# Pool-queue ordering around the indirect row scatters and gathers of the expert path in a fused two-layer attention and MoE kernel

A Trainium2 kernel in raw Bass, reviewed for correctness before it was run.

## The reference

~~~python
import numpy as np
import jax
import jax.numpy as jnp
def _softmax(x, axis=-1):
    return jax.nn.softmax(x, axis=axis)
def _gelu(x):
    return jax.nn.gelu(x, approximate=True)
def _silu(x):
    return jax.nn.silu(x)
def _sigmoid(x):
    return jax.nn.sigmoid(x)
def _layernorm(x, axis=-1, eps=1e-05):
    m = jnp.mean(x, axis=axis, keepdims=True)
    v = jnp.var(x, axis=axis, keepdims=True)
    return (x - m) / jnp.sqrt(v + eps)
def _scatter_add(tgt, idx, src, axis=0):
    return tgt.at[idx].add(src)
def _segment_sum(src, seg, n):
    return jax.ops.segment_sum(src, seg, n)
kernel_name = 'mk_prb_d2_jaxref_r8_318fe0'
def setup_inputs(seed: int=0):
    np.random.seed(seed)
    _w = jnp.asarray
    def _L0_attn_setup():
        import jax, jax.numpy as jnp
        import numpy as np
        HEADS = 4
        DIM_HEAD = 32
        EPS = 1e-05
        key = jax.random.key(seed)
        ks = jax.random.split(key, 6)
        b, n, dim = (8, 512, 128)
        hidden = HEADS * DIM_HEAD
        x = jax.random.normal(ks[0], (b, n, dim), dtype=jnp.float32)
        gamma = jnp.ones((1, 1, dim), dtype=jnp.float32)
        beta = jnp.zeros((1, 1, dim), dtype=jnp.float32)
        w_qkv = jax.random.normal(ks[1], (dim, hidden * 3), dtype=jnp.float32) / np.sqrt(dim)
        w_out = jax.random.normal(ks[2], (hidden, dim), dtype=jnp.float32) / np.sqrt(hidden)
        b_out = jnp.zeros((dim,), dtype=jnp.float32)
        return {'x': x, 'gamma': gamma, 'beta': beta, 'w_qkv': w_qkv, 'w_out': w_out, 'b_out': b_out}
    _L0_attn_in = _L0_attn_setup()
    def _L0_ffn_setup():
        import jax, jax.numpy as jnp
        import numpy as np
        DIM = 128
        HIDDEN = 256
        N_EXPERTS = 8
        TOP_K = 2
        EPS = 1e-06
        def rms_norm(x, scale, eps=EPS):
            ms = jnp.mean(jnp.square(x.astype(jnp.float32)), axis=-1, keepdims=True)
            s = scale.astype(jnp.float32) * jax.lax.rsqrt(ms + eps)
            return x * s.astype(x.dtype)
        def moe_linear(xf, ids, W):
            E = W.shape[0]
            out = jnp.zeros((xf.shape[0], W.shape[1]), dtype=xf.dtype)
            for e in range(E):
                out = out + jnp.where((ids == e)[:, None], xf @ W[e].T, 0.0)
            return out
        key = jax.random.key(seed)
        k1, k2, k3, k4 = jax.random.split(key, 4)
        x = jax.random.normal(k1, (4, 512, DIM), dtype=jnp.float32)
        norm_scale = jnp.ones((DIM,), dtype=jnp.float32)
        w_router = jax.random.normal(k2, (N_EXPERTS, DIM), dtype=jnp.float32) / np.sqrt(DIM)
        lim_up = np.sqrt(6.0 / (DIM + 2 * HIDDEN))
        w_up = jax.random.uniform(k3, (N_EXPERTS, 2 * HIDDEN, DIM), dtype=jnp.float32, minval=-lim_up, maxval=lim_up)
        lim_dn = np.sqrt(6.0 / (HIDDEN + DIM))
        w_down = jax.random.uniform(k4, (N_EXPERTS, DIM, HIDDEN), dtype=jnp.float32, minval=-lim_dn, maxval=lim_dn)
        return {'x': x, 'norm_scale': norm_scale, 'w_router': w_router, 'w_up': w_up, 'w_down': w_down}
    _L0_ffn_in = _L0_ffn_setup()
    def _L1_attn_setup():
        import math
        import jax, jax.numpy as jnp
        import numpy as np
        HEADS = 16
        DIM_HEAD = 64
        NUM_NULL_KV = 2
        ATTN_SCALE = 8.0
        LN_EPS = 1e-05
        def _alibi_slopes(heads):
            start = 2.0 ** (-2.0 ** (-(math.log2(heads) - 3.0)))
            return np.array([start * start ** i for i in range(heads)], dtype=np.float32)
        def _l2norm(t):
            return t / jnp.maximum(jnp.linalg.norm(t, axis=-1, keepdims=True), 1e-12)
        key = jax.random.key(seed)
        ks = jax.random.split(key, 5)
        b, n, dim = (4, 256, 128)
        return {'x': jax.random.normal(ks[0], (b, n, dim), dtype=jnp.float32), 'gamma': jnp.ones((dim,), dtype=jnp.float32), 'w_q': jax.random.normal(ks[1], (dim, HEADS * DIM_HEAD), dtype=jnp.float32) * 0.02, 'w_kv': jax.random.normal(ks[2], (dim, 2 * HEADS * DIM_HEAD), dtype=jnp.float32) * 0.02, 'null_kv': jax.random.normal(ks[3], (HEADS, 2 * NUM_NULL_KV, DIM_HEAD), dtype=jnp.float32), 'q_scale': jnp.ones((DIM_HEAD,), dtype=jnp.float32), 'k_scale': jnp.ones((DIM_HEAD,), dtype=jnp.float32), 'w_out': jax.random.normal(ks[4], (HEADS * DIM_HEAD, dim), dtype=jnp.float32) * 0.02}
    _L1_attn_in = _L1_attn_setup()
    def _L1_ffn_setup():
        import jax, jax.numpy as jnp
        import numpy as np
        N_EXPERTS = 8
        N_GROUP = 4
        TOPK_GROUP = 2
        TOP_K = 2
        HIDDEN = 128
        INTER = 256
        B, S = (1, 128)
        def _grouped_topk(scores):
            T, E = scores.shape
            per_group = E // N_GROUP
            group_scores = scores.reshape(T, N_GROUP, per_group).max(-1)
            _, gidx = jax.lax.top_k(group_scores, TOPK_GROUP)
            gmask = jnp.zeros((T, N_GROUP), scores.dtype).at[jnp.arange(T)[:, None], gidx].set(1.0)
            smask = jnp.repeat(gmask, per_group, axis=1)
            masked = jnp.where(smask > 0, scores, 0.0)
            topk_w, topk_ids = jax.lax.top_k(masked, TOP_K)
            topk_w = topk_w / topk_w.sum(-1, keepdims=True)
            return (topk_ids, topk_w)
        key = jax.random.key(seed)
        k1, k2, k3, k4 = jax.random.split(key, 4)
        return {'hidden_states': jax.random.normal(k1, (B, S, HIDDEN), jnp.float32), 'gate_w': jax.random.normal(k2, (N_EXPERTS, HIDDEN), jnp.float32) * 0.02, 'w13_weight': jax.random.normal(k3, (N_EXPERTS, 2 * INTER, HIDDEN), jnp.float32) * 0.02, 'w2_weight': jax.random.normal(k4, (N_EXPERTS, HIDDEN, INTER), jnp.float32) * 0.02}
    _L1_ffn_in = _L1_ffn_setup()
    _d = {'L0_attn_x': _L0_attn_in['x'], 'L0_attn_gamma': _L0_attn_in['gamma'], 'L0_attn_beta': _L0_attn_in['beta'], 'L0_attn_w_qkv': _L0_attn_in['w_qkv'], 'L0_attn_w_out': _L0_attn_in['w_out'], 'L0_attn_b_out': _L0_attn_in['b_out'], 'L0_ffn_norm_scale': _L0_ffn_in['norm_scale'], 'L0_ffn_w_router': _L0_ffn_in['w_router'], 'L0_ffn_w_up': _L0_ffn_in['w_up'], 'L0_ffn_w_down': _L0_ffn_in['w_down'], 'L1_attn_gamma': _L1_attn_in['gamma'], 'L1_attn_w_q': _L1_attn_in['w_q'], 'L1_attn_w_kv': _L1_attn_in['w_kv'], 'L1_attn_null_kv': _L1_attn_in['null_kv'], 'L1_attn_q_scale': _L1_attn_in['q_scale'], 'L1_attn_k_scale': _L1_attn_in['k_scale'], 'L1_attn_w_out': _L1_attn_in['w_out'], 'L1_ffn_gate_w': _L1_ffn_in['gate_w'], 'L1_ffn_w13_weight': _L1_ffn_in['w13_weight'], 'L1_ffn_w2_weight': _L1_ffn_in['w2_weight']}
    _x0 = _d['L0_attn_x']
    _d['L0_attn_x'] = jax.random.normal(jax.random.fold_in(jax.random.key(seed), 1), (8, 256, 128), dtype=_x0.dtype)
    del _x0
    return _d
def reference(L0_attn_x, L0_attn_gamma, L0_attn_beta, L0_attn_w_qkv, L0_attn_w_out, L0_attn_b_out, L0_ffn_norm_scale, L0_ffn_w_router, L0_ffn_w_up, L0_ffn_w_down, L1_attn_gamma, L1_attn_w_q, L1_attn_w_kv, L1_attn_null_kv, L1_attn_q_scale, L1_attn_k_scale, L1_attn_w_out, L1_ffn_gate_w, L1_ffn_w13_weight, L1_ffn_w2_weight):
    def _L0_attn_ref(x, gamma, beta, w_qkv, w_out, b_out):
        import jax, jax.numpy as jnp
        import numpy as np
        HEADS = 4
        DIM_HEAD = 32
        EPS = 1e-05
        b, n, dim = x.shape
        mean = jnp.mean(x, axis=2, keepdims=True)
        var = jnp.var(x, axis=2, keepdims=True)
        xn = (x - mean) / jnp.sqrt(var + EPS) * gamma + beta
        qkv = jnp.einsum('bnc,ck->bnk', xn, w_qkv)
        q, k, v = jnp.split(qkv, 3, axis=2)
        def to_heads(t):
            return t.reshape(b, n, HEADS, DIM_HEAD)
        q, k, v = (to_heads(q), to_heads(k), to_heads(v))
        q = q * DIM_HEAD ** (-0.5)
        k = jax.nn.softmax(k, axis=1)
        context = jnp.einsum('bnhd,bnhe->bhde', k, v)
        out = jnp.einsum('bhde,bnhd->bnhe', context, q)
        out = out.reshape(b, n, HEADS * DIM_HEAD)
        out = jnp.einsum('bnk,kc->bnc', out, w_out) + b_out
        return out + x
    def _L0_ffn_ref(x, norm_scale, w_router, w_up, w_down):
        import jax, jax.numpy as jnp
        import numpy as np
        DIM = 128
        HIDDEN = 256
        N_EXPERTS = 8
        TOP_K = 2
        EPS = 1e-06
        def rms_norm(x, scale, eps=EPS):
            ms = jnp.mean(jnp.square(x.astype(jnp.float32)), axis=-1, keepdims=True)
            s = scale.astype(jnp.float32) * jax.lax.rsqrt(ms + eps)
            return x * s.astype(x.dtype)
        def moe_linear(xf, ids, W):
            E = W.shape[0]
            out = jnp.zeros((xf.shape[0], W.shape[1]), dtype=xf.dtype)
            for e in range(E):
                out = out + jnp.where((ids == e)[:, None], xf @ W[e].T, 0.0)
            return out
        B, S, D = x.shape
        skip = x
        xn = rms_norm(x, norm_scale)
        scores = (xn @ w_router.T).astype(jnp.float32)
        scores_topk, idx = jax.lax.top_k(scores, TOP_K)
        weights = jax.nn.softmax(scores_topk, axis=-1)
        xf = jnp.broadcast_to(xn[..., None, :], (B, S, TOP_K, D)).reshape(-1, D)
        ids = idx.reshape(-1)
        up = moe_linear(xf, ids, w_up)
        u, gate = jnp.split(up, 2, axis=-1)
        h = u * jax.nn.silu(gate)
        down = moe_linear(h, ids, w_down)
        down = down.reshape(B, S, TOP_K, D)
        out = jnp.sum(down * weights[..., None].astype(down.dtype), axis=-2)
        return out + skip
    def _L1_attn_ref(x, gamma, w_q, w_kv, null_kv, q_scale, k_scale, w_out):
        import math
        import jax, jax.numpy as jnp
        import numpy as np
        HEADS = 16
        DIM_HEAD = 64
        NUM_NULL_KV = 2
        ATTN_SCALE = 8.0
        LN_EPS = 1e-05
        def _alibi_slopes(heads):
            start = 2.0 ** (-2.0 ** (-(math.log2(heads) - 3.0)))
            return np.array([start * start ** i for i in range(heads)], dtype=np.float32)
        def _l2norm(t):
            return t / jnp.maximum(jnp.linalg.norm(t, axis=-1, keepdims=True), 1e-12)
        b, n, dim = x.shape
        mu = jnp.mean(x, axis=-1, keepdims=True)
        var = jnp.mean(jnp.square(x - mu), axis=-1, keepdims=True)
        xn = (x - mu) * jax.lax.rsqrt(var + LN_EPS) * gamma
        q = (xn @ w_q).reshape(b, n, HEADS, DIM_HEAD).transpose(0, 2, 1, 3)
        kv = xn @ w_kv
        k, v = jnp.split(kv, 2, axis=-1)
        k = k.reshape(b, n, HEADS, DIM_HEAD).transpose(0, 2, 1, 3)
        v = v.reshape(b, n, HEADS, DIM_HEAD).transpose(0, 2, 1, 3)
        nkv = null_kv.reshape(HEADS, NUM_NULL_KV, 2, DIM_HEAD)
        nk = jnp.broadcast_to(nkv[:, :, 0][None], (b, HEADS, NUM_NULL_KV, DIM_HEAD))
        nv = jnp.broadcast_to(nkv[:, :, 1][None], (b, HEADS, NUM_NULL_KV, DIM_HEAD))
        k = jnp.concatenate([nk, k], axis=2)
        v = jnp.concatenate([nv, v], axis=2)
        q = _l2norm(q) * q_scale
        k = _l2norm(k) * k_scale
        sim = jnp.einsum('bhid,bhjd->bhij', q, k) * ATTN_SCALE
        j = n + NUM_NULL_KV
        rows = jnp.arange(n)
        cols = jnp.arange(j)
        dist = -jnp.abs(cols[None, :] - (rows[:, None] + NUM_NULL_KV)).astype(sim.dtype)
        slopes = jnp.asarray(_alibi_slopes(HEADS))
        sim = sim + dist[None, None] * slopes[None, :, None, None]
        causal_mask = cols[None, :] > rows[:, None] + NUM_NULL_KV
        neg = -jnp.finfo(sim.dtype).max
        sim = jnp.where(causal_mask[None, None], neg, sim)
        attn = jax.nn.softmax(sim, axis=-1)
        out = jnp.einsum('bhij,bhjd->bhid', attn, v)
        out = out.transpose(0, 2, 1, 3).reshape(b, n, HEADS * DIM_HEAD)
        return out @ w_out
    def _L1_ffn_ref(hidden_states, gate_w, w13_weight, w2_weight):
        import jax, jax.numpy as jnp
        import numpy as np
        N_EXPERTS = 8
        N_GROUP = 4
        TOPK_GROUP = 2
        TOP_K = 2
        HIDDEN = 128
        INTER = 256
        B, S = (1, 128)
        def _grouped_topk(scores):
            T, E = scores.shape
            per_group = E // N_GROUP
            group_scores = scores.reshape(T, N_GROUP, per_group).max(-1)
            _, gidx = jax.lax.top_k(group_scores, TOPK_GROUP)
            gmask = jnp.zeros((T, N_GROUP), scores.dtype).at[jnp.arange(T)[:, None], gidx].set(1.0)
            smask = jnp.repeat(gmask, per_group, axis=1)
            masked = jnp.where(smask > 0, scores, 0.0)
            topk_w, topk_ids = jax.lax.top_k(masked, TOP_K)
            topk_w = topk_w / topk_w.sum(-1, keepdims=True)
            return (topk_ids, topk_w)
        Bm, Sm, H = hidden_states.shape
        x = hidden_states.reshape(-1, H)
        T = x.shape[0]
        scores = jax.nn.softmax(x @ gate_w.T, axis=-1)
        topk_ids, topk_w = _grouped_topk(scores)
        combine = jnp.zeros((T, N_EXPERTS), x.dtype).at[jnp.arange(T)[:, None], topk_ids].add(topk_w)
        gu = jnp.einsum('th,eih->tei', x, w13_weight)
        gate, up = (gu[..., :INTER], gu[..., INTER:])
        act = jax.nn.silu(gate) * up
        act = act * combine[:, :, None]
        out = jnp.einsum('tei,ehi->th', act, w2_weight)
        return out.reshape(Bm, Sm, H)
    x = L0_attn_x
    xn = _layernorm(x, axis=-1)
    x = x + _L0_attn_ref(xn, L0_attn_gamma, L0_attn_beta, L0_attn_w_qkv, L0_attn_w_out, L0_attn_b_out) + _L0_ffn_ref(xn, L0_ffn_norm_scale, L0_ffn_w_router, L0_ffn_w_up, L0_ffn_w_down)
    xn = _layernorm(x, axis=-1)
    x = x + _L1_attn_ref(xn, L1_attn_gamma, L1_attn_w_q, L1_attn_w_kv, L1_attn_null_kv, L1_attn_q_scale, L1_attn_k_scale, L1_attn_w_out) + _L1_ffn_ref(xn, L1_ffn_gate_w, L1_ffn_w13_weight, L1_ffn_w2_weight)
    return x
_drawn_inputs = setup_inputs
def setup_inputs(seed=0):
    import zlib
    import numpy as np
    out = dict(_drawn_inputs(seed))
    spreads = {'L0_attn_gamma': (1.0, 0.6),
     'L0_attn_beta': (0.0, 0.1),
     'L0_attn_b_out': (0.0, 0.1),
     'L0_ffn_norm_scale': (1.0, 0.567),
     'L1_attn_gamma': (1.0, 0.6),
     'L1_attn_q_scale': (1.0, 0.6),
     'L1_attn_k_scale': (1.0, 0.6)}
    factors = {'L1_attn_w_q': 3.581,
     'L1_attn_w_kv': 2.904,
     'L1_attn_null_kv': 3.992,
     'L1_ffn_gate_w': 8.0,
     'L1_ffn_w13_weight': 8.0,
     'L1_ffn_w2_weight': 8.0}
    for name, (base, spread) in spreads.items():
        noise = np.random.default_rng([zlib.crc32(name.encode()), seed]).standard_normal(out[name].shape)
        drawn = base * np.exp(spread * noise) if base else spread * noise
        out[name] = jnp.asarray(drawn.astype(out[name].dtype))
    for name, factor in factors.items():
        out[name] = (out[name] * factor).astype(out[name].dtype)
    return out
~~~

## The kernel before

This version failed with a data race:

~~~text
RaceCondition: Serialization hazard (Pool instruction with Q7 core 4 reading SBUF partitions 64-79 then Pool instruction with Q7 core 0 reading SBUF partitions 64-79): the earlier instruction completes at semaphore $157 >= 512 and engine Pool has only waited for $157 >= 0 when the current instruction issues; two Q7 cores both reading, or both writing, the same 16 SBUF partitions at the same time can corrupt data and hang the Pool engine (seen on trn2 hardware). Make the Pool engine wait for the earlier instruction's completion before it issues the current one.
Earlier instruction:
I-308 :  PL DMACopy out=[dt.float32@sorted_rows_set:[[128, 5120], [1, 128]]] in=[dt.float32@xf_all_set+1920:[[2048, 128], [1, 128]], dt.uint32@pos_set+31:[[32, 128], [1, 1]], R[Pool_last_index_306]] queue=qPoolDynamic mode=Copy oob_is_err=True cce_op=AluOpType.bypass single_packet=False ant_dge_precooked=False  update:S[scattered]+=16
Current instruction:
I-314 :  PL TensorTensor wait:S[nv_in]>=48 out=[dt.float32r@nvbd_set+65536:[[1024, 16], [1, 1024]]] in=[dt.float32@taken_set+65536:[[1024, 16], [1, 1024]], dt.float32@nvbd_set+65536:[[1024, 16], [1, 1024]]] op=AluOpType.subtract  update:S[nv_set]++1
~~~

Parts that the change does not touch are left out, as marked.

~~~python
from contextlib import ExitStack
import numpy as np
import concourse.bass as bass
from concourse import mybir
F32 = mybir.dt.float32
F32R = mybir.dt.float32r
U32 = mybir.dt.uint32
ALU = mybir.AluOpType
ACT = mybir.ActivationFunctionType
AX = mybir.AxisListType
P = 128
B, S, D = 8, 256, 128
T = S // P
TILES = B * T
E = 8
HID = 256
HB = HID // P
H0, DH0 = 4, 32
H1, DH1 = 16, 64
HD1 = H1 * DH1
HP = H1 // 2
NULL = 2
KEYS = NULL + S
SIM_SCALE = 8.0
GROUPS = 4
LN_EPS, RMS_EPS = 1e-5, 1e-6
HALF = 8
STEPS = T * HP
ROUND = STEPS + 6
PIECES = 2 * ROUND
NULL_PARTS = (0, 32, 64)
NULL_ROWS = 96
FAR = 1e38
FMAX = float(np.finfo(np.float32).max)
PAIRS = (2 * TILES + E) // 2
SLOTS = 2 * PAIRS
ROWS = SLOTS * P
EXPERT_AT = [2, 4, 6, 8, 10, 12, 14, 16]
RING = 6
# ... lines 40 to 61 left out
def build(nc, x, w_small, w_up0, w_dn0, w_qk1, w_v1, w_out1, w_up1, w_dn1, null_k, null_v, consts, distance, out):
    ctx = ExitStack()
    with ctx:
        def sb(name, shape, dt=F32):
            return ctx.enter_context(nc.sbuf_tensor(name, shape, dt))
        def sem(name):
            return ctx.enter_context(nc.semaphore(name))
        def progress(name, names):
            return Progress(sem(name), names)
        sorted_rows = nc.dram_tensor("sorted_rows", (ROWS, D), F32, kind="Internal").ap()
        expert_rows = nc.dram_tensor("expert_rows", (ROWS, D), F32, kind="Internal").ap()
# ... lines 73 to 196 left out
        QUARTER = E * 2 * HID // 4
        def quarter(t, c):
            return flat(t)[:, c * QUARTER:(c + 1) * QUARTER]
        def raw_up(layer, c):
            if layer == 0:
                return bias[:].rearrange("p h n -> p (h n)")[:, c * QUARTER:(c + 1) * QUARTER]
            return (flat(xf_all) if c < 2 else moe_buf)[:, c % 2 * QUARTER:(c % 2 + 1) * QUARTER]
        def two_banks(name):
            return ctx.enter_context(nc.psum_tensor(name, [P, 1024], F32))
        b_upA, b_upB, b_rest, b_last = two_banks("b_upA"), two_banks("b_upB"), two_banks("b_rest"), two_banks("b_last")
        b_gate, b_up = b_upA[:, 0:512], b_upA[:, 512:1024]
        b_sim = [b_upB[:, 0:512], b_upB[:, 512:1024]]
        b_prT, b_y = b_rest[:, 0:512], b_rest[:, 512:1024]
        b_pv, b_front = b_last[:, 0:512], b_last[:, 512:1024]
        turn_ring = [b_gate, b_up, *b_sim]
        mix_ring = [*turn_ring, b_pv, b_front]
        b_logit, b_count = b_y, b_prT
        pair_up = [b_upA, b_upB]
        pair_T = [b_pv, b_front]
        b_hidT, b_rows = b_prT, b_y
        def proj_bank(b, n):
            return turn_banks[n % 3] if b == 0 else b_front
        turn_banks = [b_front, *b_sim]
        def turn_bank(name):
            return turn_banks[TURNS.index(name) % 3]
        x_in = [sem(f"x_in{g}") for g in range(B)]
        small_in, const_in, up0_in, dn0_in = (sem(n) for n in ("small_in", "const_in", "up0_in", "dn0_in"))
        wqk_in, wv_in, wout_in, dn1_in, null_in, dist_in = (sem(n) for n in ("wqk_in", "wv_in", "wout_in", "dn1_in", "null_in", "dist_in"))
        up1_in = [sem(f"up1_in{i}") for i in range(2)]
        half_set, warm_set = sem("half_set"), sem("warm_set")
        pad_set = sem("pad_set")
        bias_set = sem("bias_set")
        qscale_set = sem("qscale_set")
        up_hi, up_lo = [sem(f"up_hi{i}") for i in range(2)], [sem(f"up_lo{i}") for i in range(2)]
        wqk_hi, wqk_lo = sem("wqk_hi"), sem("wqk_lo")
        null_dve, null_pool, null_pe = sem("null_dve"), sem("null_pool"), sem("null_pe")
        nv_in, nv_zero, nv_high, nv_set = (sem(n) for n in ("nv_in", "nv_zero", "nv_high", "nv_set"))
        zero_set, zero_in = sem("zero_set"), sem("zero_in")
        row_stats, row_aggr, row_var, row_sd, row_r = (sem(n) for n in ("row_stats", "row_aggr", "row_var", "row_sd", "row_r"))
        z_set, z_turned, zT_set, xaT_set, logit_set, router0_set = (
            sem(n) for n in ("z_set", "z_turned", "zT_set", "xaT_set", "logit_set", "router0_set"))
        xf_set, keep_set, acc_set = sem("xf_set"), sem("keep_set"), sem("acc_set")
        routed, counted = sem("routed"), sem("counted")
        gap_exp = sem("gap_exp")
        scattered = sem("scattered")
        kT_null = sem("kT_null")
        rows_loaded = [sem(f"rows_loaded{i}") for i in range(4)]
        rows_stored = sem("rows_stored")
        rows_taken = [sem(f"rows_taken{i}") for i in range(2)]
        out_stored = sem("out_stored")
        QKT = [f"qkT{n}" for n in range(8)]
        PROJ = [f"proj{n}" for n in range(8)]
        TURNS = QKT[:4] + [x for n in range(4) for x in (f"qkT{n + 4}", f"v{n}")]
        SS = lambda n: [f"ss{n}", f"floor{n}"]
        LN = lambda r: [f"stats{r}", f"aggr{r}"]
        mix_pe = {n: sem(f"mixpe_{n}") for n in ("qk", "vk", "ctx", "mix", "out")}
        mix_act = {n: sem(f"mixact_{n}") for n in ("kexp", "vk", "mix")}
        mix_dve = {n: sem(f"mixdve_{n}") for n in ("nkmax", "rksum", "qsT", "ctxT", "add")}
        pair_pe = {n: sem(f"pairpe_{n}") for n in ("turn", "up", "hidT", "down")}
        pair_act = {n: sem(f"pairact_{n}") for n in ("xh", "th", "hidT", "out")}
        pair_dve = {n: sem(f"pairdve_{n}") for n in ("xl", "ga", "hid")}
        pe_f1 = progress("pe_f1", ["T1", "logit1"] + PROJ + TURNS)
        act_f1 = progress("act_f1", ["xaT1", "xfT1", "xa_h", "rexp0", "rexp1"] + [x for n in range(8) for x in (f"proj{n}", f"sq{n}")] + TURNS + ["xfh1"])
        pool_f1 = progress("pool_f1", ["var0", "rstd0", "var1", "rstd1"] + [f"rn{n}" for n in range(8)] + ["xfl1"])
        unit = progress("unit", [f"nrm{n}" for n in range(8)])
        dve_f1 = progress("dve_f1", ["first", "x1"] + LN(0) + ["xn1"] + LN(1) + ["tin1", "xa_l", "rt1", "nrmax"]
                          + [x for n in range(8) for x in SS(n)]
                          + ["rsum", "prob", "group", "gmax", "gidx", "gidxf", "gone", "gmask", "masked", "max", "idx", "idxf"]
                          + ["den1", "rden", "rdenh", "tw1", "one1", "cw1"])
        pe_moe = progress("pe_moe", moe_order(["g"], ["dn"], ["u"]))
        act_moe = progress("act_moe", moe_order(["th"], []))
        dve_moe = progress("dve_moe", moe_order(["ga"], ["y"], ["hid"]))
        def piece_of(n):
            return n // 4, n // 2 % 2, n % 2
        def unit_vectors(engine, n):
            w, t, g = piece_of(n)
            part = qk[:, w, t, g * 512:g * 512 + 512].rearrange("p (h d) -> p h d", h=HALF)
            norms = rn[:, w, t, g * HALF:(g + 1) * HALF]
            engine.tensor_tensor(part, part, norms.unsqueeze(2).to_broadcast([P, HALF, DH1]), ALU.mult)\
                .then_inc(*unit(f"nrm{n}"))
        def expert_before(b, e):
            return (b, e - 1) if e else (b - 1, E - 1)
        def head_order(per_step):
            return [n for p in range(ROUND) for n in per_step(p)]
        def halves_at(p, late):
            return [(p - late) // 4] if p >= late and (p - late) % 4 == 0 and (p - late) // 4 < STEPS // 4 else []
        def pe_head_steps(p):
            out = [f"pnT{h}" for h in halves_at(p, 6)] + [f"op{h}" for h in halves_at(p, 8)]
            if p < STEPS:
                out += [f"simA{p}", f"simB{p}"]
            out += [f"prT{p - 1}"] * (1 <= p <= STEPS)
            out += [f"pv{p - 3}"] * (3 <= p < STEPS + 3)
            return out + [f"pvn{h}" for h in halves_at(p, 6)]
        def dve_head_steps(p):
            out = [f"add{h}" for h in halves_at(p, 8)] + [f"pnT{h}" for h in halves_at(p, 6)]
            if 1 <= p <= STEPS:
                out += [f"norm{p - 1}"]
            if p < STEPS:
                out += [f"simA{p}", f"simB{p}", f"rl{p}"]
            return out
        def act_head_steps(p):
            out = [f"oT{h}" for h in halves_at(p, 7)]
            out += [f"exp{ab}{p}" for ab in "AB"] if p < STEPS else []
            return out + [f"prT{p - 1}"] * (1 <= p <= STEPS)
        pe_heads = progress("pe_heads", head_order(pe_head_steps))
        dve_heads = progress("dve_heads", head_order(dve_head_steps))
        act_heads = progress("act_heads", head_order(act_head_steps))
        pool_heads = progress("pool_heads", [f"{n}{p}" for p in range(STEPS) for n in ("pnh", "pnl")])
        def heads(step):
            return lambda b, p: step(b, p) if b >= 0 else None
        def front(front1, i):
            return lambda b, p: front1(b + 1, 2 * p + i) if b + 1 < B else None
        def all_rounds(*steps):
            for b in range(-1, B):
                for p in range(ROUND):
                    for step in steps:
                        step(b, p)
        raw_qk = zeros
        ZEROINGS = len(range(0, ROWS * D // P, 2 * HD1))
        PROJ_AT = [10 + 3 * n for n in range(8)]
        SQUARE_AT = [k + 1 for k in PROJ_AT]
        ROOT_AT = [k + 2 for k in PROJ_AT]
        route = progress("route", ["lg", "max0", "hit0", "named0", "least0", "pick0", "rest", "max1", "hit1", "named1", "least1", "pick1",
                                   "both", "rank", "gap", "before", "fill", "ntile", "upto", "base", "first", "place", "own0", "own1",
                                   "posf0", "posf1", "pos", "past", "slotf", "slots", "den", "w0", "w1", "share"])
        def ROUTED(name):
            return route.sem, route.index[name]
        pair_h, pair_l = (xa_h, xf_h), (xa_l, xf_l)
        def pair_th(s):
            return th[s % 2][:].rearrange("p (t n) -> p t n", t=2)
        def pair_half(s, which):
            return pair_up[s % 2][:].rearrange("p (t n) -> p t n", t=2)[:, :, which * HID:(which + 1) * HID]
        def half_tiles(h):
            return slice(h * TILES // 2, (h + 1) * TILES // 2)
        block = ctx.enter_context(nc.Block())
        @block.sync
        def _(sp):
            sp.sem_inc(out_stored, 16)
            for g in range(B):
                sp.dma_start(x_all[:, T * g:T * g + T], x[g].rearrange("(t p) d -> p t d", p=P)).then_inc(x_in[g], 16)
                if g == 1:
                    sp.dma_start(cst[:], consts).then_inc(const_in, 16)
                    sp.dma_start(small[:], w_small).then_inc(small_in, 16)
            sp.wait_ge(zero_set, 1)
            flat_rows = sorted_rows.rearrange("(p r) d -> p (r d)", p=P)
            for at in range(0, ROWS * D // P, 2 * HD1):
                n = min(2 * HD1, ROWS * D // P - at)
                sp.dma_start(flat_rows[:, at:at + n], zeros[:, 0:n]).then_inc(zero_in, 16)
            sp.dma_start(bias[:].rearrange("p h n -> p (h n)")[:, 0:4 * QUARTER], w_up0).then_inc(up0_in, 16)
            sp.dma_start(dist, distance).then_inc(dist_in, 16)
            sp.dma_start(nkw[:].rearrange("p a d -> p (a d)"), null_k).then_inc(null_in, 16)
            sp.wait_ge(zero_in, 16 * ZEROINGS)
            sp.dma_start(raw_qk, w_qk1).then_inc(wqk_in, 16)
            for row in NULL_PARTS:
                sp.dma_start(raw_nv[row:row + NULL * HALF].rearrange("p a d -> p (a d)"), null_v).then_inc(nv_in, 16)
            sp.dma_start(flat(down), w_dn0).then_inc(dn0_in, 16)
            sp.dma_start(wv1[:], w_v1).then_inc(wv_in, 16)
            sp.dma_start(wout1[:].rearrange("p h c -> p (h c)"), w_out1).then_inc(wout_in, 16)
            def load_rows(s):
                if s >= 4:
                    sp.wait_ge(pair_pe["turn"], s - 3)
                sp.dma_start(rows_in[s % 4], sorted_rows[2 * s * P:2 * (s + 1) * P].rearrange("(t p) d -> p t d", p=P))\
                    .then_inc(rows_loaded[s % 4], 16)
            sp.wait_ge(scattered, 16 * 2 * TILES)
            for s in range(4):
                load_rows(s)
            sp.dma_start(flat(xf_all), w_up1[:, 0:2 * QUARTER]).then_inc(up1_in[0], 16)
            for s in range(PAIRS):
                sp.wait_ge(pair_act["out"], s + 1)
                sp.dma_start(expert_rows[2 * s * P:2 * (s + 1) * P].rearrange("(t p) d -> p t d", p=P), rows_out[s % 2])\
                    .then_inc(rows_stored, 16)
                if s + 4 < PAIRS:
                    load_rows(s + 4)
            sp.wait_ge(rows_stored, 16 * PAIRS)
            sp.dma_start(moe_buf[:, 0:2 * QUARTER], w_up1[:, 2 * QUARTER:4 * QUARTER]).then_inc(up1_in[1], 16)
            sp.dma_start(flat(down), w_dn1).then_inc(dn1_in, 16)
            for b in range(B):
                sp.wait_ge(*dve_heads.at(b, f"add{STEPS // 4 - 1}"))
                sp.wait_ge(*dve_moe.at(b, f"y{E - 1}"))
                sp.dma_start(out[b].rearrange("(t p) d -> p t d", p=P), acc1[:]).then_inc(out_stored, 16)
            sp.wait_ge(out_stored, 16 * (B + 1))
        @block.gpsimd
        def _(pool):
            for prog in (pool_f1, unit, pool_heads):
                pool.sem_inc(prog.sem, 2 * prog.per)
            nc.gpsimd.memset(halves[:], -0.5).then_inc(half_set, 1)
            nc.gpsimd.memset(nvbd[:].bitcast(F32), 0.0).then_inc(nv_zero, 1)
            nc.gpsimd.memset(pn3[:].bitcast(F32), 0.0).then_inc(nv_zero, 1)
            for h in range(2):
                pool.wait_ge(row_r, 6 * h + 6)
                for i in range(TILES)[half_tiles(h)]:
                    ins = nc.gpsimd.tensor_scalar(xf_all[:, i], x_all[:, i], rowmv[:, i, 0:1], rowr[:, 2, i:i + 1], ALU.subtract, ALU.mult)
                ins.then_inc(xf_set, 1)
            pool.wait_ge(zero_in, 16 * ZEROINGS)
            pool.wait_ge(xf_set, 2)
            pool.wait_ge(*ROUTED("pos"))
            for k in range(2):
                for i in range(TILES):
                    nc.gpsimd.indirect_dma_start(out=sorted_rows, out_offset=bass.IndirectOffsetOnAxis(ap=pos[:, k, i:i + 1], axis=0),
                                                 in_=xf_all[:, i], in_offset=None).then_inc(scattered, 16)
            pool.wait_ge(null_dve, 3)
            pool.wait_ge(half_set, 1)
            nc.gpsimd.tensor_tensor(nk_ss[:, 2:4], nk_ss[:, 0:2], halves[0:NULL * H1, 0:2], ALU.pow).then_inc(null_pool, 1)
            pool.wait_ge(nv_high, 3)
            pool.wait_ge(nv_in, 48)
            low = slice(NULL_PARTS[2], NULL_PARTS[2] + NULL * HALF)
            nc.gpsimd.tensor_tensor(nvbd[low], raw_nv[low], nvbd[low].bitcast(F32), ALU.subtract).then_inc(nv_set, 1)
            def take_rows(b):
                if b == 0:
                    pool.wait_ge(nv_set, 1)
                    pool.wait_ge(rows_stored, 16 * PAIRS)
                pool.wait_ge(*dve_f1.at(b - 2, "x1"))
                for t in range(T):
                    for k in range(2):
                        nc.gpsimd.indirect_dma_start(out=taken_rows[b % 2][:, t, k], out_offset=None, in_=expert_rows,
                                                     in_offset=bass.IndirectOffsetOnAxis(ap=pos[:, k, T * b + t:T * b + t + 1], axis=0))\
                            .then_inc(rows_taken[b % 2], 16)
            def inverse_std(b, r, eps=LN_EPS):
                pool.wait_ge(*dve_f1.at(b, f"aggr{r}"))
                nc.gpsimd.tensor_scalar(var[r][:], mv[r][:, :, 1], eps, None, ALU.add).then_inc(*pool_f1(f"var{r}"))
                pool.wait_ge(*pool_f1.at(b, f"var{r}"))
                nc.gpsimd.tensor_tensor(rstd[r][:], var[r][:], halves[:, 0:T], ALU.pow).then_inc(*pool_f1(f"rstd{r}"))
            def front1(b, k):
                if k in (1, 4):
                    inverse_std(b, k // 4)
                if k == 12 and b + 1 < B:
                    take_rows(b + 1)
                for n in [n for n in range(8) if k == ROOT_AT[n]]:
                    w, t, g = piece_of(n)
                    hs = slice(g * HALF, (g + 1) * HALF)
                    pool.wait_ge(*dve_f1.at(b, f"floor{n}"))
                    nc.gpsimd.tensor_tensor(rn[:, w, t, hs], ss[:, w, t, hs], halves[:, 0:HALF], ALU.pow).then_inc(*pool_f1(f"rn{n}"))
                    if b:
                        pool.wait_ge(*pool_f1.at(b, f"rn{n}"))
                        unit_vectors(nc.gpsimd, n)
                if k == PIECES - 1:
                    pool.wait_ge(*act_f1.at(b, "xfh1"))
                    pool.wait_ge(*pe_moe.at(b - 1, f"u{E - 1}"))
                    nc.gpsimd.tensor_tensor(xf_l[:], xfT[:], xf_h[:].bitcast(F32), ALU.subtract).then_inc(*pool_f1("xfl1"))
            def scores(b, p):
                if 1 <= p <= STEPS:
                    p1 = p - 1
                    if p1 >= 4 and p1 % 4 == 0:
                        pool.wait_ge(*pe_heads.at(b, f"pnT{p1 // 4 - 1}"))
                    if p1 == 0:
                        pool.wait_ge(nv_zero, 2)
                        pool.wait_ge(*pe_heads.at(b - 1, f"pnT{STEPS // 4 - 1}"))
                    pool.wait_ge(*dve_heads.at(b, f"norm{p1}"))
                    at = p1 % 4 * 2 * NULL
                    null = prb[p1 % 2][:, :, 0:NULL]
                    part = pn3[:].rearrange("p (g c) -> p g c", c=32)[:, :, at:at + 2 * NULL].rearrange("p g (i j) -> p g i j", i=2)
                    for g in (0, 2):
                        ins = nc.gpsimd.tensor_copy(part[:, g], null)
                    ins.then_inc(*pool_heads(f"pnh{p1}"))
                    pool.wait_ge(*pool_heads.at(b, f"pnh{p1}"))
                    nc.gpsimd.tensor_tensor(part[:, 1], null, part[:, 0].bitcast(F32), ALU.subtract).then_inc(*pool_heads(f"pnl{p1}"))
            take_rows(0)
            all_rounds(heads(scores), front(front1, 0), front(front1, 1))
        @block.scalar
        def _(act):
            for prog in (act_f1, act_moe, act_heads):
                act.sem_inc(prog.sem, 2 * prog.per)
            for h in range(2):
                act.wait_ge(row_var, 3 * h + 3)
                tiles = half_tiles(h)
                nc.scalar.activation(rowsd[:, :, tiles], rowvar[:, :, tiles], ACT.Sqrt).then_inc(row_sd, 1)
            def turned(g):
                act.wait_ge(z_turned, g + 1)
                nc.scalar.activation(zT[:, g], turn_ring[g % 4][:, 0:S], ACT.Copy).then_inc(zT_set, 1)
            def attention_input(g):
                act.wait_ge(small_in, 16)
                act.wait_ge(zT_set, g + 1)
                nc.scalar.activation(xaT_all[:, g], zT[:, g], ACT.Identity, bias=beta0, scale=gamma0).then_inc(xaT_set, 1)
            for g in range(B):
                turned(g)
            for g in range(B):
                attention_input(g)
            act.wait_ge(*ROUTED("gap"))
            nc.scalar.activation(share[:, 1], share[:, 0], ACT.Exp).then_inc(gap_exp, 1)
            act.wait_ge(keep_set, 3)
            for i in range(TILES):
                ins = nc.scalar.activation(acc_all[:, i], x_all[:, i], ACT.Identity, bias=keep[:, 1, i:i + 1], scale=keep[:, 0, i:i + 1])
            ins.then_inc(acc_set, 1)
            def split_up(layer, c):
                act.wait_ge(up1_in[c // 2] if layer else up0_in, 16)
                if layer:
                    nc.scalar.activation(quarter(up_h, c), raw_up(1, c), ACT.Copy).then_inc(up_hi[1], 1)
                else:
                    nc.scalar.activation(quarter(up_h, c), raw_up(0, c), ACT.Copy, scale=rms_scale).then_inc(up_hi[0], 1)
            def biases(heads):
                act.wait_ge(dist_in, 16)
                act.wait_ge(up_lo[0], 4)
                for h in heads:
                    nc.scalar.activation(bias[:, h], dist, ACT.Copy, scale=slopes()[h]).then_inc(bias_set, 1)
            def mixing(tick):
                if tick < B:
                    g = tick
                    act.wait_ge(mix_dve["nkmax"], g + 1)
                    if g >= 3:
                        act.wait_ge(mix_pe["vk"], g - 2)
                    nc.scalar.activation(keT[g % 3], mix_ring[g % RING][:, S:2 * S], ACT.Exp, bias=nkmax[:, g:g + 1], accum_out=ksum[:, 0, g:g + 1])\
                        .then_inc(mix_act["kexp"], 1)
                if 0 <= tick - 1 < B:
                    g = tick - 1
                    act.wait_ge(mix_pe["vk"], g + 1)
                    if g >= 2:
                        act.wait_ge(mix_pe["ctx"], g - 1)
                    nc.scalar.activation(vk[g % 2].rearrange("p a t c -> p (a t c)"), mix_ring[g % RING], ACT.Copy).then_inc(mix_act["vk"], 1)
                if 0 <= tick - 3 < B:
                    g = tick - 3
                    act.wait_ge(mix_pe["mix"], g + 1)
                    if g >= 2:
                        act.wait_ge(mix_pe["out"], g - 1)
                    nc.scalar.activation(mix[g % 2][:], mix_ring[g % RING][:, P:P + D], ACT.Copy).then_inc(mix_act["mix"], 1)
            for tick in range(B + 5):
                mixing(tick)
                if 1 <= tick < 5:
                    split_up(0, tick - 1)
                if 5 <= tick < 7:
                    act.wait_ge(wqk_in, 16)
                    c = slice((tick - 5) * HD1, (tick - 4) * HD1)
                    nc.scalar.activation(wqk_h[:, c], raw_qk[:, c], ACT.Copy).then_inc(wqk_hi, 1)
                if tick >= 7:
                    biases(range(2 * (tick - 7), 2 * (tick - 6)))
            biases(range(12, H1))
            act.wait_ge(nv_in, 48)
            act.wait_ge(nv_zero, 1)
            for row in NULL_PARTS:
                rows = slice(row, row + NULL * HALF)
                nc.scalar.activation(nvbd[rows], raw_nv[rows], ACT.Copy).then_inc(nv_high, 1)
            def pair_input(s):
                act.wait_ge(pair_pe["turn"], s + 1)
                if s >= 2:
                    act.wait_ge(pair_pe["up"], s - 1)
                nc.scalar.activation(pair_h[s % 2][:], pair_T[s % 2][:, 0:2 * P], ACT.Copy).then_inc(pair_act["xh"], 1)
            def pair_gate(s):
                act.wait_ge(pair_pe["up"], s + 1)
                if s >= 2:
                    act.wait_ge(pair_pe["hidT"], s - 1)
                nc.scalar.activation(pair_th(s), pair_half(s, 1), ACT.Tanh, scale=0.5).then_inc(pair_act["th"], 1)
            def pair_hidden(s):
                act.wait_ge(pair_pe["hidT"], s + 1)
                if s >= 2:
                    act.wait_ge(pair_pe["down"], s - 1)
                nc.scalar.activation(hidT[s % 2].rearrange("p a q -> p (a q)"), b_hidT, ACT.Copy).then_inc(pair_act["hidT"], 1)
            def pair_out(s):
                act.wait_ge(pair_pe["down"], s + 1)
                if s >= 2:
                    act.wait_ge(rows_stored, 16 * (s - 1))
                nc.scalar.activation(rows_out[s % 2].rearrange("p t d -> p (t d)"), b_rows[:, 0:2 * D], ACT.Copy).then_inc(pair_act["out"], 1)
            for s in range(2):
                pair_input(s)
            for s in range(PAIRS + 2):
                if s < PAIRS:
                    pair_gate(s)
                if s + 2 < PAIRS:
                    pair_input(s + 2)
                if s >= 2:
                    pair_out(s - 2)
                if 1 <= s <= PAIRS:
                    pair_hidden(s - 1)
            def front1(b, k):
                if k == 8:
                    act.wait_ge(*pe_f1.at(b, "T1"))
                    act.wait_ge(*pe_f1.at(b - 1, "v3"))
                    nc.scalar.activation(xaT[:], b_front[:, 0:S], ACT.Copy, scale=gamma1).then_inc(*act_f1("xaT1"))
                    act.wait_ge(*pool_f1.at(b - 1, "xfl1"))
                    nc.scalar.activation(xfT[:], b_front[:, S:2 * S], ACT.Copy).then_inc(*act_f1("xfT1"))
                    act.wait_ge(*act_f1.at(b, "xaT1"))
                    nc.scalar.activation(xa_h[:], xaT[:], ACT.Copy).then_inc(*act_f1("xa_h"))
                if k == 10:
                    act.wait_ge(*dve_f1.at(b, "nrmax"))
                    for t in range(T):
                        nc.scalar.activation(prob[:, t], rt[:, t], ACT.Exp, bias=tw[:, 0, t:t + 1],
                                             accum_out=tw[:, 1, t:t + 1]).then_inc(*act_f1(f"rexp{t}"))
                if 12 <= k < 16 and b == 0:
                    split_up(1, k - 12)
                for n in [n for n in range(8) if k == PROJ_AT[n]]:
                    act.wait_ge(*pe_f1.at(b, f"proj{n}"))
                    if n == 0:
                        act.wait_ge(*pe_f1.at(b - 1, "qkT7"))
                    part = qk[:, n // 4, n // 2 % 2, n % 2 * 512:n % 2 * 512 + 512]
                    nc.scalar.activation(part, proj_bank(b, n), ACT.Copy).then_inc(*act_f1(f"proj{n}"))
                    act.wait_ge(*act_f1.at(b, f"proj{n}"))
                    act.wait_ge(*(dve_f1.at(b, f"ss{n - 1}") if n else dve_f1.at(b - 1, "ss7")))
                    nc.scalar.activation(sq, part, ACT.Square).then_inc(*act_f1(f"sq{n}"))
                if 34 <= k < 42:
                    n = k - 34
                    w, t, g = n // 4, n // 2 % 2, n % 2
                    act.wait_ge(*pe_f1.at(b, f"qkT{n}"))
                    if n == 0:
                        act.wait_ge(qscale_set, 2)
                        act.wait_ge(*pe_heads.at(b - 1, f"simB{STEPS - 1}"))
                    dst = kT[:, 4 * g:4 * g + 4, NULL + t * P:NULL + (t + 1) * P] if w else qT[:, 4 * g:4 * g + 4, t * P:(t + 1) * P]
                    nc.scalar.activation(dst,
                                         turn_bank(f"qkT{n}").rearrange("p (h q) -> p h q", h=4), ACT.Copy,
                                         **({} if w else {"scale": qscale[:]})).then_inc(*act_f1(f"qkT{n}"))
                if 38 <= k < 42:
                    n = k - 38
                    act.wait_ge(*pe_f1.at(b, f"v{n}"))
                    if n == 0:
                        act.wait_ge(*pe_heads.at(b - 1, f"pv{STEPS - 1}"))
                    nc.scalar.activation(v[:, n // 2, n % 2 * 512:n % 2 * 512 + 512], turn_bank(f"v{n}"), ACT.Copy)\
                        .then_inc(*act_f1(f"v{n}"))
                if k == PIECES - 1:
                    act.wait_ge(*act_f1.at(b, "xfT1"))
                    act.wait_ge(*pe_moe.at(b - 1, f"u{E - 1}"))
                    nc.scalar.activation(xf_h[:], xfT[:], ACT.Copy).then_inc(*act_f1("xfh1"))
            def tanh(b, p):
                for half in halves_at(p, 7):
                    act.wait_ge(*(pe_heads.at(b, f"op{half - 1}") if half else pe_heads.at(b - 1, f"op{STEPS // 4 - 1}")))
                    act.wait_ge(*pe_heads.at(b, f"pvn{half}"))
                    nc.scalar.activation(oT[:].rearrange("p a q -> p (a q)"), b_pv, ACT.Copy)\
                        .then_inc(*act_heads(f"oT{half}"))
                for e in experts_at(p):
                    act.wait_ge(*pe_moe.at(b, f"g{e}"))
                    if e < 2:
                        act.wait_ge(*pe_moe.at(b - 1, f"dn{E - 2 + e}"))
# ... lines 615 to 638 left out
        def _(dve):
# ... lines 640 to 848 left out
            def front1(b, k):
                mine = acc_all[:, T * b:T * b + T] if b < B else None
                if k == 0:
                    dve.wait_ge(rows_taken[b % 2], 16 * 2 * T * (b // 2 + 1))
                    for c in range(2):
                        for t in range(T):
# ... lines 855 to 1318 left out
SMALL, SMALL_COLS = table([("wq0", P), ("wk0", P), ("wv0", P), ("wout0", D), ("router0", E), ("router1", E), ("b_out", D),
                           ("gamma0", 1), ("beta0", 1), ("rms", 1), ("gamma1", 1), ("qs2", 1), ("ks2", 1)])
CONST, CONST_COLS = table([("ident", P), ("ones", P), ("head_mask", P), ("iota8", E), ("below", P), ("iota_neg", E), ("restart", P),
# ... lines 1322 to 1341 left out
def kernel(**inputs):
# ... lines 1343 to 1379 left out
    args = [nc.dram_tensor(n, v.shape, _mybir.dt.from_np(v.dtype), kind="ExternalInput").ap() for n, v in arrays.items()]
    args.append(nc.dram_tensor("result", (B, S, D), _mybir.dt.float32, kind="ExternalOutput").ap())
# ... lines 1382 to 1385 left out
~~~

## The change

The Pool engine scatters normalised rows into expert order with indirect DMAs, prepares the null key and value constants, and later gathers expert results back per batch. The change therefore makes Pool wait for all scatter DMAs before its next arithmetic, and for each batch's gather DMAs before it leaves `take_rows`. The data flow and all other engines stay as they were.

~~~diff
--- before.py
+++ after.py
@@ -393,8 +393,9 @@
             for k in range(2):
                 for i in range(TILES):
                     nc.gpsimd.indirect_dma_start(out=sorted_rows, out_offset=bass.IndirectOffsetOnAxis(ap=pos[:, k, i:i + 1], axis=0),
                                                  in_=xf_all[:, i], in_offset=None).then_inc(scattered, 16)
+            pool.wait_ge(scattered, 16 * 2 * TILES)
             pool.wait_ge(null_dve, 3)
             pool.wait_ge(half_set, 1)
             nc.gpsimd.tensor_tensor(nk_ss[:, 2:4], nk_ss[:, 0:2], halves[0:NULL * H1, 0:2], ALU.pow).then_inc(null_pool, 1)
             pool.wait_ge(nv_high, 3)
@@ -410,8 +411,9 @@
                     for k in range(2):
                         nc.gpsimd.indirect_dma_start(out=taken_rows[b % 2][:, t, k], out_offset=None, in_=expert_rows,
                                                      in_offset=bass.IndirectOffsetOnAxis(ap=pos[:, k, T * b + t:T * b + t + 1], axis=0))\
                             .then_inc(rows_taken[b % 2], 16)
+                pool.wait_ge(rows_taken[b % 2], 16 * 2 * T * (b // 2 + 1))
             def inverse_std(b, r, eps=LN_EPS):
                 pool.wait_ge(*dve_f1.at(b, f"aggr{r}"))
                 nc.gpsimd.tensor_scalar(var[r][:], mv[r][:, :, 1], eps, None, ALU.add).then_inc(*pool_f1(f"var{r}"))
                 pool.wait_ge(*pool_f1.at(b, f"var{r}"))
~~~

## The check

The check is the build for the chip, then a run in the instruction-level simulator with its race detector on. The run must end, and the outputs must be finite and agree with the reference within bounds. The ways it can end:

A. it passes
B. a data race: two accesses to the same memory (SBUF, PSUM or DRAM) that nothing orders, a PSUM bank conflict among them
C. a semaphore race: a wait that different increments can meet, or an increment or clear that is not ordered with a wait and can change what the wait sees
D. deadlock or hang: instructions wait on each other for ever, whether the build finds the cycle, the simulator stops, or the run times out
E. NaN or inf turns up in an output or on the way
F. wrong values: finite, but they differ from the reference by more than the check allows
G. a read of memory that was never written or still holds another tile's data, or an access out of bounds
H. the build refuses the kernel: no space, an operand or instruction that the hardware rules do not allow, or a check of the builder such as low-precision accumulation
I. the chip stops the program with an error

## The review, before the run

**The reported hazard.** `nvbd[low]` covers partitions 64-79, and the report says core 0 serves it. The scatters read `pos` over 128 partitions, so core 4 reads partitions 64-79. The Trainium skill's GPSIMD reference says consecutive Pool instructions are no barrier between cores, so a wait is needed.

- There are 2 × TILES = 32 scatters of +16 each, 512 in all. `pool.wait_ge(scattered, 16 * 2 * TILES)` asks for 512, the value the report names. It is the full total, so no subset of increments can meet it.

**Other Pool history on partitions 64-79 before `nvbd[low]`.**
- Writes: the last write by core 4 is the final `xf_all` `tensor_scalar`, covered by `pool.wait_ge(xf_set, 2)`. The three memsets come earlier in the same per-core order. Pool has not waited on `nv_zero` for the `pn3` memset, but completion of the later `xf_all` instruction implies it.
- Reads: the `nk_ss` pow covers partitions 0-31 on cores 0 and 1, so it does not overlap.
- After it: `take_rows(0)` starts with `pool.wait_ge(nv_set, 1)`, so core 0 has finished before core 4 reads `pos` again.
- Every other Pool operand shown (`rn`, `ss`, `qk`, `var`, `rstd`, `xf_l`, `pn3`, `prb`) appears to start at partition 0. No further core mismatch is visible.

**The second wait.**
- Each `take_rows(b)` issues T × 2 = 4 gathers, 64 increments on `rows_taken[b % 2]`. The wait is 64 × (b // 2 + 1): 64, 128, 192, 256 for b = 0, 2, 4, 6, and the same for odd b.
- The DVE uses the same value. Now that Pool drains every gather, two batches never share a semaphore in flight.

**Deadlock.**
- Both new waits follow the issue of DMAs that need nothing more from any engine.
- The scatter's prerequisites (`zero_in`, `xf_set`, `ROUTED("pos")`) come earlier in Pool order. The failing run passed them and the `nk_ss` operation, so `null_pool` is not needed to produce `pos`.
- `take_rows(b + 1)` runs at k = 12 of `front1(b)`. It waits on `x1` of batch b − 1, which DVE finished a round earlier. The added stall costs time only.

**Buffers.**
- `raw_nv` lies in the gather buffer (`taken_set` in the report). ACT reads it before `nv_high` reaches 3, Pool before `nv_set`, and the gather waits on `nv_set`. Safe.
- `xf_all` is refilled by SP with `w_up1` only after `scattered` reaches 512. Safe against the scatters.
- `expert_rows` is read after `rows_stored` reaches 16 × 20 = 320, the total. Safe.
- `pn3` is rewritten after `pnT` of the previous group. For p1 = 4, Pool waits on `pnT0`, which needs `pnl3`; there is no cycle.

**Null-value layout.** `pn3` holds high, low, high blocks and `nvbd` holds high, high, low. That gives hi·hi + lo·hi + hi·lo, and both padding areas are zeroed. The change leaves the numerics alone.

**What the earlier run does not cover.** Pool stopped at the null-value subtraction, which follows the ACT step just before the pair loop. The expert phase and all of layer 1 have no evidence from that run.

The least trusted place is `act.wait_ge(rows_stored, 16 * (s - 1))` in `pair_out`. Stores s − 2 and s − 1 can both be in flight on the one semaphore. The DMA page of the Trainium skill says completions spread over 16 engines, so 8 + 8 partial increments could meet the value before store s − 2 has landed. Most loads with intermediate waits use separate semaphores (`rows_loaded`, `x_in`); this store does not. If the detector takes same-queue DMAs in issue order, this passes. The large DVE and PE bodies are not shown, so aliasing in the expert phase cannot be closed line by line.

The reported fault is fully closed and nothing new can block. The remaining risk lies in unexecuted older code.

A 0.66, B 0.12, C 0.07, D 0.04, E 0.01, F 0.06, G 0.02, H 0.01, I 0.01

Forecast: A.

## The result

The version deadlocked.

~~~text
DeadlockException: Deadlock detected!
simulate(): machine quiescent with 5 timeline(s) still parked — deadlock:
  core 0 I-1638: parked on SemWait { wait: SyncWait { sync_type: semaphore, id: 180, ant_name: Some("pairpe_turn"), wait_mode: sem_ge_imm, wait_value: Some(5), wait_reg: None }, receive_overhead_ns: 4 }
  core 0 I-318: parked on SemWait { wait: SyncWait { sync_type: semaphore, id: 163, ant_name: Some("rows_stored"), wait_mode: sem_ge_imm, wait_value: Some(320), wait_reg: None }, receive_overhead_ns: 8 }
  core 0 I-3976: parked on SemWait { wait: SyncWait { sync_type: semaphore, id: 184, ant_name: Some("pairact_xh"), wait_mode: sem_ge_imm, wait_value: Some(5), wait_reg: None }, receive_overhead_ns: 11 }
  core 0 I-7820: parked on SemWait { wait: SyncWait { sync_type: semaphore, id: 159, ant_name: Some("rows_loaded0"), wait_mode: sem_ge_imm, wait_value: Some(32), wait_reg: None }, receive_overhead_ns: 12 }
  core 0 I-85: parked on SemWait { wait: SyncWait { sync_type: semaphore, id: 187, ant_name: Some("pairact_out"), wait_mode: sem_ge_imm, wait_value: Some(1), wait_reg: None }, receive_overhead_ns: 0 }
  Core 0: PE waits for SP, SP waits for ACT, ACT waits for PE.
  Core 0: PE is stuck at I-7820 (EventSemaphore, just before kernel.py:1112): rows_loaded0 (Sem159) is 16 and must be >= 32. SP I-87 (DMACopy, kernel.py:358) would add 16, but comes 1 instruction after I-85, where SP is stuck; 3 more instructions would add to it.
  Core 0: SP is stuck at I-85 (DMACopy, kernel.py:366): pairact_out (Sem187) is 0 and must be >= 1. ACT I-1641 (Activation, kernel.py:548) would add 1, but comes 2 instructions after I-1638, where ACT is stuck; 19 more instructions would add to it.
  Core 0: ACT is stuck at I-1638 (EventSemaphore, just before kernel.py:533): pairpe_turn (Sem180) is 4 and must be >= 5. PE I-7822 (Matmult, kernel.py:1112) would add 1, but comes 2 instructions after I-7820, where PE is stuck; 15 more instructions would add to it.
  Core 0: PL is stuck at I-318 (EventSemaphore, just before kernel.py:412): rows_stored (Sem163) is 0 and must be >= 320. SP I-85 (DMACopy, kernel.py:366) would add 16, but SP is stuck at it; 19 more instructions would add to it.
  Core 0: DVE is stuck at I-3976 (EventSemaphore, just before kernel.py:821): pairact_xh (Sem184) is 4 and must be >= 5. ACT I-1639 (Activation, kernel.py:533) would add 1, but comes 1 instruction after I-1638, where ACT is stuck; 15 more instructions would add to it.
~~~

## The repair

A later version passed the same check. Against the failing version:

~~~diff
--- before.py
+++ after.py
@@ -235,19 +235,19 @@
         row_stats, row_aggr, row_var, row_sd, row_r = (sem(n) for n in ("row_stats", "row_aggr", "row_var", "row_sd", "row_r"))
         z_set, z_turned, zT_set, xaT_set, logit_set, router0_set = (
             sem(n) for n in ("z_set", "z_turned", "zT_set", "xaT_set", "logit_set", "router0_set"))
         xf_set, keep_set, acc_set = sem("xf_set"), sem("keep_set"), sem("acc_set")
         routed, counted = sem("routed"), sem("counted")
         gap_exp = sem("gap_exp")
         scattered = sem("scattered")
         kT_null = sem("kT_null")
         rows_loaded = [sem(f"rows_loaded{i}") for i in range(4)]
-        rows_stored = sem("rows_stored")
+        rows_stored = [sem(f"rows_stored{i}") for i in range(2)]
         rows_taken = [sem(f"rows_taken{i}") for i in range(2)]
         out_stored = sem("out_stored")
         QKT = [f"qkT{n}" for n in range(8)]
         PROJ = [f"proj{n}" for n in range(8)]
         TURNS = QKT[:4] + [x for n in range(4) for x in (f"qkT{n + 4}", f"v{n}")]
         SS = lambda n: [f"ss{n}", f"floor{n}"]
         LN = lambda r: [f"stats{r}", f"aggr{r}"]
         mix_pe = {n: sem(f"mixpe_{n}") for n in ("qk", "vk", "ctx", "mix", "out")}
         mix_act = {n: sem(f"mixact_{n}") for n in ("kexp", "vk", "mix")}
@@ -356,24 +356,25 @@
                 if s >= 4:
                     sp.wait_ge(pair_pe["turn"], s - 3)
                 sp.dma_start(rows_in[s % 4], sorted_rows[2 * s * P:2 * (s + 1) * P].rearrange("(t p) d -> p t d", p=P))\
                     .then_inc(rows_loaded[s % 4], 16)
             sp.wait_ge(scattered, 16 * 2 * TILES)
             for s in range(4):
                 load_rows(s)
             sp.dma_start(flat(xf_all), w_up1[:, 0:2 * QUARTER]).then_inc(up1_in[0], 16)
             for s in range(PAIRS):
+                if s + 4 < PAIRS:
+                    load_rows(s + 4)
                 sp.wait_ge(pair_act["out"], s + 1)
                 sp.dma_start(expert_rows[2 * s * P:2 * (s + 1) * P].rearrange("(t p) d -> p t d", p=P), rows_out[s % 2])\
-                    .then_inc(rows_stored, 16)
-                if s + 4 < PAIRS:
-                    load_rows(s + 4)
-            sp.wait_ge(rows_stored, 16 * PAIRS)
+                    .then_inc(rows_stored[s % 2], 16)
+            for i in range(2):
+                sp.wait_ge(rows_stored[i], 16 * PAIRS // 2)
             sp.dma_start(moe_buf[:, 0:2 * QUARTER], w_up1[:, 2 * QUARTER:4 * QUARTER]).then_inc(up1_in[1], 16)
             sp.dma_start(flat(down), w_dn1).then_inc(dn1_in, 16)
             for b in range(B):
                 sp.wait_ge(*dve_heads.at(b, f"add{STEPS // 4 - 1}"))
                 sp.wait_ge(*dve_moe.at(b, f"y{E - 1}"))
                 sp.dma_start(out[b].rearrange("(t p) d -> p t d", p=P), acc1[:]).then_inc(out_stored, 16)
             sp.wait_ge(out_stored, 16 * (B + 1))
         @block.gpsimd
         def _(pool):
@@ -399,19 +400,20 @@
             pool.wait_ge(half_set, 1)
             nc.gpsimd.tensor_tensor(nk_ss[:, 2:4], nk_ss[:, 0:2], halves[0:NULL * H1, 0:2], ALU.pow).then_inc(null_pool, 1)
             pool.wait_ge(nv_high, 3)
             pool.wait_ge(nv_in, 48)
             low = slice(NULL_PARTS[2], NULL_PARTS[2] + NULL * HALF)
             nc.gpsimd.tensor_tensor(nvbd[low], raw_nv[low], nvbd[low].bitcast(F32), ALU.subtract).then_inc(nv_set, 1)
             def take_rows(b):
                 if b == 0:
                     pool.wait_ge(nv_set, 1)
-                    pool.wait_ge(rows_stored, 16 * PAIRS)
+                    for i in range(2):
+                        pool.wait_ge(rows_stored[i], 16 * PAIRS // 2)
                 pool.wait_ge(*dve_f1.at(b - 2, "x1"))
                 for t in range(T):
                     for k in range(2):
                         nc.gpsimd.indirect_dma_start(out=taken_rows[b % 2][:, t, k], out_offset=None, in_=expert_rows,
                                                      in_offset=bass.IndirectOffsetOnAxis(ap=pos[:, k, T * b + t:T * b + t + 1], axis=0))\
                             .then_inc(rows_taken[b % 2], 16)
                 pool.wait_ge(rows_taken[b % 2], 16 * 2 * T * (b // 2 + 1))
             def inverse_std(b, r, eps=LN_EPS):
                 pool.wait_ge(*dve_f1.at(b, f"aggr{r}"))
@@ -538,19 +540,19 @@
                 nc.scalar.activation(pair_th(s), pair_half(s, 1), ACT.Tanh, scale=0.5).then_inc(pair_act["th"], 1)
             def pair_hidden(s):
                 act.wait_ge(pair_pe["hidT"], s + 1)
                 if s >= 2:
                     act.wait_ge(pair_pe["down"], s - 1)
                 nc.scalar.activation(hidT[s % 2].rearrange("p a q -> p (a q)"), b_hidT, ACT.Copy).then_inc(pair_act["hidT"], 1)
             def pair_out(s):
                 act.wait_ge(pair_pe["down"], s + 1)
                 if s >= 2:
-                    act.wait_ge(rows_stored, 16 * (s - 1))
+                    act.wait_ge(rows_stored[s % 2], 16 * (s // 2))
                 nc.scalar.activation(rows_out[s % 2].rearrange("p t d -> p (t d)"), b_rows[:, 0:2 * D], ACT.Copy).then_inc(pair_act["out"], 1)
             for s in range(2):
                 pair_input(s)
             for s in range(PAIRS + 2):
                 if s < PAIRS:
                     pair_gate(s)
                 if s + 2 < PAIRS:
                     pair_input(s + 2)
                 if s >= 2:
~~~

## Why

**The fault.** The cycle lies in the expert pair phase, between the SP loop and the ACT loop. The diff touches neither. Trips are counted from zero.

ACT issues `pair_input(0)` and `pair_input(1)` first. Its loop then runs in this order:
- s = 0: `pair_gate(0)`, `pair_input(2)`.
- s = 1: `pair_gate(1)`, `pair_input(3)`, `pair_hidden(0)`.
- s = 2: `pair_gate(2)`, `pair_input(4)`, `pair_out(0)`, `pair_hidden(1)`.

So `pair_input(4)`, which waits for `pair_pe["turn"]` at 5, stands before `pair_out(0)`, the first increment of `pair_act["out"]`.

SP issues `load_rows(0)` to `load_rows(3)`. At s = 0 it runs `sp.wait_ge(pair_act["out"], s + 1)`, then the store, and only then `load_rows(s + 4)`. So load 4 stands behind the wait for `pair_act["out"]` at 1.

On PE the wait for `rows_loaded0` at 32 stands before I-7822, the matmul that would raise `pairpe_turn` from 4 to 5. Loads 0 and 4 share that semaphore, so 32 means load 4 has landed.

ACT therefore waits for PE's fifth turn, PE waits for SP's load 4, and SP waits for ACT's `pair_out(0)`. The printed values agree:
- `pairpe_turn` is 4 against 5.
- `rows_loaded0` is 16 against 32.
- `pairact_out` is 0 against 1, and "19 more instructions would add to it", which makes 20 = PAIRS.

DVE, short of the fifth `pairact_xh`, and Pool, at `rows_stored` 0 against 320, are held by the cycle and are not part of it.

**In general.** ACT issues `pair_input(n)` at step n − 2. By then it has issued outputs 0 to n − 5, which is n − 4 increments. The old SP order put load n behind `pair_act["out"]` at n − 3. It asked for one output too many, from the first reuse of a load buffer.

**The repair.** The lines that cure it move `if s + 4 < PAIRS: load_rows(s + 4)` ahead of the wait on `pair_act["out"]`. The last `pair_act["out"]` wait in front of load n is then the previous trip's, n − 4, which ACT can meet. Load 4 has none in front of it, and its own guard asks for `pair_pe["turn"]` at 1. For later loads the buffer guard `s - 3` asks for less than ACT has already waited for before those outputs, so the move brings no new block and no early overwrite. This is a cure, because a real ordering cycle is gone.

Splitting `rows_stored` in two has nothing to do with this deadlock: it stood at 0, and no store had been issued. Its totals fit: 20 stores, ten per semaphore, 160 = `16 * PAIRS // 2`. It removes the case where stores s − 2 and s − 1 share one count. Whether the detector would have rejected the old form is not run.

**The original change.** The wait on `scattered` did its work. The earlier run stopped at the `nvbd` subtraction, while this one reached the `rows_stored` wait in `take_rows(0)`, behind `nv_set`. The added wait on `rows_taken` was not reached here; it remains in the version that passed. The SP and ACT loops are the same before the change, so by the code the cycle was already there and the race report ended that run first.

**Not settled.** The PE body is left out; its place in the cycle rests on the tool message. Whether putting `pair_out` ahead of `pair_input` on ACT would also work is not run.

## On a chip

Yes, it would hang: each of the three engines takes the waits of its own stream in order and blocks on a semaphore that only the next, or a DMA that the next has yet to issue, can raise, so no timing frees them. This rests on the order of the SP and ACT lines, the tool message, and the Trainium skill page "Debugging Trainium Hangs", which lists an unsatisfiable set of semaphore waits as a cause of kernel hangs.

## The review in hindsight

The step that went wrong is the deadlock paragraph: "Both new waits follow the issue of DMAs that need nothing more from any engine." That is true, but the paragraph tests the added waits and the waits around them on Pool, and no wait of the pair phase. The closing paragraph's "nothing new can block" is true as well, but D at 0.04 treated the older waits as if they had been shown to complete.

The review had noted the opposite: "The expert phase and all of layer 1 have no evidence from that run." A region the printed run had not reached needed the same walk as new code, and it got a few buffer checks, a check of one semaphore's partial counts and no walk of engine order.

The printed lines were enough for that walk. SP preloads four pairs and issues load 4 after `sp.wait_ge(pair_act["out"], s + 1)`. ACT, at s = 2, calls `pair_input(s + 2)` before `pair_out(s - 2)`. The PE body is left out, but turning pair 4 must read the rows of load 4, and the guard `sp.wait_ge(pair_pe["turn"], s - 3)` shows that turns consume the load buffers. Writing down which step first needs load 4 closes the cycle in three lines.

The work on the change itself was right: 32 scatters give 512, and the run passed that point. The doubt about `rows_stored` as one shared semaphore matches a line the repair also changed, but it was not this failure.

## What to carry to other kernels

When a change clears a fault that stopped an earlier run, treat everything behind that point as unexecuted and check its waits too, whether or not the diff touches them. For a ring of N load buffers, take the first reuse, here load 4 with N = 4, and write down on each engine what stands in front of it in program order. If the loader, before it issues that load, waits for an output that the consumer issues only after needing that load, the ring deadlocks on its first wrap.
